# A change to a kernel

A Trainium2 kernel in raw Bass. Each change is traced through the code before it is run; then its result is given, and at the end why.

## The inputs

From the reference program:

~~~python
kernel_name = 'mk_decoder_postln_d1_seqx_r4_542f23'
~~~

The reference program's inputs, by name, type and shape:

~~~text
x: float32 [8, 512, 256]
ctx_1024: float32 [8, 512, 256]
L0_attn_Wqkv: float32 [256, 768]
L0_attn_Wout: float32 [256, 256]
L0_xattn_w_q: float32 [256, 256]
L0_xattn_b_q: float32 [256]
L0_xattn_w_k: float32 [256, 256]
L0_xattn_b_k: float32 [256]
L0_xattn_w_v: float32 [256, 256]
L0_xattn_b_v: float32 [256]
L0_xattn_w_o: float32 [256, 256]
L0_xattn_b_o: float32 [256]
L0_ffn_gate_w: float32 [8, 256]
L0_ffn_we_gate: float32 [8, 256, 256]
L0_ffn_we_up: float32 [8, 256, 256]
L0_ffn_we_down: float32 [8, 256, 256]
L0_ffn_ws_gate: float32 [512, 256]
L0_ffn_ws_up: float32 [512, 256]
L0_ffn_ws_down: float32 [256, 512]
~~~

## The kernel

This version passes the check below. Parts that the changes do not touch are left out, as marked.

~~~python
import concourse.bass as bass
from concourse import mybir
from contextlib import ExitStack
from dataclasses import dataclass, field
import numpy as np
F32 = mybir.dt.float32
F32R = mybir.dt.float32r
ALU = mybir.AluOpType
ACT = mybir.ActivationFunctionType
AX = mybir.AxisListType
P = 128
B, T, D = 8, 512, 256
# ... lines 13 to 18 left out
NSC, RING = 3, 4
SKIP_AT, SKIP = 13, 2
LEAD = 7
# ... lines 22 to 24 left out
STEPS = NG * TT
# ... lines 26 to 41 left out
        12: [("ln1", 1, -3), ("xt", 0, -1)], 13: [("nm1", 0, -2)], 14: [("xt", 1, -1)], 15: [("q", 0, 1)],
    },
    SECOND: {
        0: [("qf", 0, 1), ("k", 0, 1)], 1: [("nm1", 1, -2), ("ot0", 0, 0)], 2: [("kf", 0, 1), ("ot0", 1, 0), ("q", 1, 1)],
        3: [("ot0", 2, 0), ("k", 1, 1)], 4: [("qf", 1, 1), ("ot0", 3, 0)], 5: [("nm1", 2, -2), ("kf", 1, 1), ("v", 0, 1)],
        6: [("nt0", 0, 0), ("x1b", 0, -1)], 7: [("nt0", 1, 0)], 8: [("w0", 0, 0)], 9: [("nm1", 3, -2), ("w0", 1, 0)],
        10: [("v", 1, 1), ("ln0", 0, 0)], 11: [("ln0", 1, 0)], 12: [("c", 0, -1)], 13: [("nm0", 0, 1)], 15: [("cq", 0, -1)],
    },
}
S0 = {
    0: [("qf", 0, 1), ("k", 0, 1)], 1: [("nm0", 1, 0)], 2: [("kf", 0, 1), ("q", 1, 1)], 3: [("k", 1, 1)], 4: [("qf", 1, 1)],
    5: [("nm0", 2, 0), ("kf", 1, 1), ("v", 0, 1)], 9: [("nm0", 3, 0)], 10: [("v", 1, 1)], 11: [("x", 0, 2)], 13: [("nm0", 0, 1)],
    15: [("q", 0, 2)],
}
S1 = {
    0: [("qf", 0, 2), ("k", 0, 2)], 1: [("nm0", 1, 1), ("ot0", 0, 0)], 2: [("kf", 0, 2), ("ot0", 1, 0), ("q", 1, 2)],
    3: [("ot0", 2, 0), ("k", 1, 2)], 4: [("qf", 1, 2), ("ot0", 3, 0)], 5: [("nm0", 2, 1), ("kf", 1, 2), ("v", 0, 2)],
    6: [("nt0", 0, 0)], 7: [("nt0", 1, 0)], 8: [("w0", 0, 0)], 9: [("nm0", 3, 1), ("w0", 1, 0)], 10: [("v", 1, 2), ("ln0", 0, 0)],
    11: [("ln0", 1, 0)], 12: [("c", 0, 0), ("xt", 0, 0)], 13: [("nm0", 0, 2)], 14: [("xt", 1, 0)], 15: [("cq", 0, 0)],
}
S2 = {
    0: [("ck", 0, 0)], 1: [("nm0", 1, 2), ("ot0", 0, 1)], 2: [("ot0", 1, 1), ("cq", 1, 0)],
    3: [("ot0", 2, 1), ("ck", 1, 0)], 4: [("ot0", 3, 1), ("cv", 0, 0)], 5: [("nm0", 2, 2), ("cv", 1, 0)], 6: [("nt0", 0, 1), ("x1b", 0, 0)],
    7: [("nt0", 1, 1)], 8: [("w0", 0, 1)], 9: [("nm0", 3, 2), ("w0", 1, 1)], 10: [("ln0", 0, 1)], 11: [("ln0", 1, 1), ("x", 0, 3)],
    12: [("xt", 0, 1)], 13: [("nm1", 0, 0)], 14: [("xt", 1, 1)], 15: [("q", 0, 3)],
}
S7 = {11: [("ln1", 0, -3), ("c", 0, -1)], 15: [("cq", 0, -1)]}
C5 = {
    0: [("ck", 0, 6)], 1: [("nm1", 1, 5), ("ot0", 0, 7)], 2: [("ot0", 1, 7), ("cq", 1, 6)],
    3: [("ot0", 2, 7), ("ck", 1, 6)], 4: [("ot0", 3, 7), ("cv", 0, 6)], 5: [("nm1", 2, 5), ("cv", 1, 6)], 6: [("nt0", 0, 7), ("x1b", 0, 6)],
    7: [("nt0", 1, 7)], 8: [("w0", 0, 7)], 9: [("nm1", 3, 5), ("w0", 1, 7)], 10: [("ln0", 0, 7)], 11: [("ln0", 1, 7), ("c", 0, 7)],
    12: [("xt", 0, 7)], 13: [("nm1", 0, 6)], 14: [("xt", 1, 7)], 15: [("cq", 0, 7)],
}
C6 = {
    0: [("ck", 0, 7)], 1: [("nm1", 1, 6), ("ot1", 0, 5)], 2: [("ot1", 1, 5), ("cq", 1, 7)],
    3: [("ot1", 2, 5), ("ck", 1, 7)], 4: [("ot1", 3, 5), ("cv", 0, 7)], 5: [("nm1", 2, 6), ("cv", 1, 7)], 7: [("nt1", 0, 5)],
    8: [("nt1", 1, 5)], 9: [("nm1", 3, 6), ("w1", 0, 5)], 10: [("w1", 1, 5)], 11: [("ln1", 0, 5)], 12: [("ln1", 1, 5)],
    13: [("nm1", 0, 7)], 14: [("x1b", 0, 7)],
}
AHEAD = 3
GATE = B + 3
C7 = {
    0: [("c", 0, B)], 1: [("nm1", 1, 7), ("ot1", 0, 6)], 2: [("ot1", 1, 6)], 3: [("ot1", 2, 6)], 4: [("ot1", 3, 6), ("c", 0, B + 1)],
    5: [("nm1", 2, 7)], 6: [("nt1", 0, 6)], 7: [("nt1", 1, 6)], 8: [("w1", 0, 6), ("c", 0, B + 2)],
    9: [("nm1", 3, 7), ("w1", 1, 6), ("c", 0, B + 3)], 10: [("xt", 0, B), ("ln1", 0, 6)], 11: [("xt", 1, B), ("ln1", 1, 6)], 12: [("xt", 0, B + 1)],
    13: [("xt", 1, B + 1)], 14: [("xt", 0, B + 2), ("x1b", 0, 8)], 15: [("xt", 1, B + 2)],
}
PER = {"q": 2, "k": 2, "v": 2, "ck": 2, "cv": 2, "xt": 2, "cq": 2, "nt0": 2, "nt1": 2, "w0": 2, "w1": 2,
       "ot0": TT, "ot1": TT, "nm0": NG, "nm1": NG, "x": 1, "c": 1}
AFTER_ACT = ("ck", "cq", "xt", "nt0", "nt1")
SPLIT = ("q", "k", "ck", "cq", "xt", "nt0", "nt1", "nm0", "nm1", "x", "c")
def exists(b):
    return not isinstance(b, int) or 0 <= b < B
def shifted(table, k):
    return {s: [(kind, n, k + off) for kind, n, off in table[s] if exists(k + off)] for s in table}
@dataclass
class Half:
    name: str
    table: dict
    before: object
    cur: tuple = None
    nxt: tuple = None
    prv: tuple = None
    older: tuple = None
    tail: tuple = None
    k: object = None
    loads: dict = field(default_factory=dict)
    own: dict = field(default_factory=dict)
    cross: dict = field(default_factory=dict)
    stacks: dict = field(default_factory=dict)
    result: dict = field(default_factory=dict)
    clear: object = None
    def behind(self, s):
        if s:
            return [(*t, self.slots) for t in self.table.get(s - 1, [])]
        return [(*t, self.before.slots) for t in self.before.table.get(STEPS - 1, [])] if self.before else []
    def maxima(self, s):
        if s >= STEPS - LEAD:
            inst, first = self.nxt, TT * (s - (STEPS - LEAD))
        else:
# ... lines 122 to 128 stand in the diff
                users += [None] * SKIP
            for j in range(HG):
                if turn:
                    users.append(("max", *turn[j]))
                users += [t for t in self.table.get(s, []) if is_job(t[0]) and j == job_at(t[0])]
        return users
    def owners(self):
        last = self.before.owners() if self.before else [None] * RING
        for i, user in enumerate(self.ring_users(), self.base):
            last[i % RING] = user or last[i % RING]
        return last
    @property
    def base(self):
        if self.name in ("first", "second") or not self.before:
            return 0
        return (self.before.base + len(self.before.ring_users())) % RING
    @property
    def slots(self):
        return {u[0:2] if u[0] != "max" else ("max", u[1][0], u[2]): i % RING
                for i, u in enumerate(self.ring_users(), self.base) if u}
def is_job(kind):
    return kind in PER and kind not in ("x", "c")
def job_at(kind):
    return NM_AT if kind in ("nm0", "nm1") else JOB_AT
BANK_AT = {(SELF, 0): 1, (SELF, 1): 2, (CROSS, B - 2): 2, (CROSS, B - 1): 0}
def score_bank(inst, n):
    at = inst[0] if not isinstance(inst[1], int) else BANK_AT.get(inst, inst[0])
    return (n + at) % NSC
def previous(inst):
    a, b = inst
    if a == SELF:
        before = (CROSS, b - 3) if exists(b - 3) else (SELF, b - 1)
    else:
        before = (SELF, b + LAG) if exists(b + LAG) else (CROSS, b - 1)
    return alive(before)
def values_room(inst):
    return 2 if isinstance(inst[1], int) and inst in ((SELF, 1), (CROSS, B - 2)) else inst[0]
def alive(inst):
    return inst if exists(inst[1]) else None
def stacks_of(cur, nxt, prv):
    return {0: (cur, prv, 3), 4: (nxt, cur, 0), 8: (nxt, cur, 1), 12: (nxt, cur, 2)}
def first(k, before=None):
    cur, nxt, prv = alive((SELF, k)), alive((CROSS, k - 2)), alive((CROSS, k - 3))
    return Half("first", shifted(TASKS[FIRST], k), before, cur, nxt, prv, alive((SELF, k - 1)), prv,
                k=k, loads={2: [("x", k + 1), ("xin", k)]}, cross={1: (k - 2, 0), 6: (k - 2, 1)},
                stacks=stacks_of(cur, nxt, prv), result={14: k - 3}, clear=k)
def second(k, before=None):
    cur, nxt, prv = alive((CROSS, k - 2)), alive((SELF, k + 1)), alive((SELF, k))
    return Half("second", shifted(TASKS[SECOND], k), before, cur, nxt, prv, alive((CROSS, k - 3)), prv,
                k=k, loads={2: [("c", k - 1)]}, own={3: (k + 1, 0), 7: (k + 1, 1)}, stacks=stacks_of(cur, nxt, prv))
def before_loop():
    lead = first(-1)
    lead.loads, lead.clear = {}, None
    own = second(-1, lead)
    own.loads = {8: [("x", 1)]}
    own.table = {**own.table, 11: [("x", 0, 1)], 15: [("q", 0, 1)]}
    s0, s1, s2, c0 = (SELF, 0), (SELF, 1), (SELF, 2), (CROSS, 0)
    own0 = Half("own0", S0, own, s0, s1, None, None, None, loads={2: [("xin", 0), ("x", 2)]}, own={3: (1, 0), 7: (1, 1)},
                stacks=stacks_of(s0, s1, None), clear=0)
    own1 = Half("own1", S1, own0, s1, s2, s0, None, s0, loads={2: [("c", 0)], 11: [("xin", 1)]}, own={3: (2, 0), 7: (2, 1)},
                stacks=stacks_of(s1, s2, s0), clear=1)
    own2 = Half("own2", S2, own1, s2, c0, s1, s0, s1, loads={2: [("x", 3)], 11: [("xin", 2)]}, cross={1: (0, 0), 6: (0, 1)},
                stacks=stacks_of(s2, c0, s1), clear=2)
    out = second(2, own2)
    out.older = s1
    return [lead, own, own0, own1, own2, out]
def behind_loop():
    s7, c4, c5, c6, c7 = (SELF, B - 1), (CROSS, B - 4), (CROSS, B - 3), (CROSS, B - 2), (CROSS, B - 1)
    seventh = first(B - 1, second(B - 2))
    seventh.table = {**seventh.table, **shifted(S7, B - 1)}
    seventh.loads[2].append(("c", B - 2))
    fifth = Half("cross5", C5, seventh, c5, c6, s7, c4, s7, loads={2: [("c", B - 1)]}, cross={1: (B - 2, 0), 6: (B - 2, 1)},
                 stacks=stacks_of(c5, c6, s7))
    sixth = Half("cross6", C6, fifth, c6, c7, c5, s7, c5, loads={9: [("ahead", 0)], 12: [("ahead", 1), ("ahead", 2)]},
                 cross={1: (B - 1, 0), 6: (B - 1, 1)},
                 stacks=stacks_of(c6, c7, c5), result={14: B - 3})
    last = Half("cross7", C7, sixth, c7, None, c6, c5, c6, loads={0: [("ahead", 3)]}, stacks={0: (c7, c6, 3)}, result={14: B - 2})
    post = Half("post", shifted(TASKS[FIRST], B + 2), last, None, None, c7, c6, c7, result={14: B - 1})
    return [seventh, fifth, sixth, last, post]
def upto(kind, b, n):
# ... lines 209 to 215 left out
def attention_phase(nc, x, xT, cT, w_att, tables, b_cols, bo_rows, x2, hbm_self, hbm_cross, slots_x, sums,
# ... lines 217 to 221 left out
    with ExitStack() as ctx:
# ... lines 223 to 262 left out
        ps_ring = ctx.enter_context(nc.psum_tensor("ps_ring", [P, RING, T], F32))
# ... lines 264 to 284 left out
        def every_period(eng, half):
            for h in before_loop():
                half(h)
            for k in range(3, B - 1):
                half(first(k, second(k - 1)))
                half(second(k, first(k)))
# ... lines 291 to 667 left out
        def _(dve):
# ... lines 669 to 776 left out
            def half(h):
                slots = h.slots
                for s in range(STEPS):
                    turn = h.maxima(s)
# ... lines 781 to 786 left out
                    for kind, n, b, of in behind:
                        if kind not in ("nm0", "nm1") and not (turn and kind in AFTER_ACT):
                            task(kind, n, b, of.get((kind, n)))
                    for j in range(HG):
                        if j == 1 and turn:
# ... lines 792 to 798 left out
                        if turn:
                            inst, n = turn[j]
# ... lines 801 to 805 left out
        def _(pe):
# ... lines 807 to 835 left out
            def turn(n, slot, src):
                for t in range(TT):
                    ins = nc.tensor.transpose(bank(slot)[:, P * t:P * t + P], src[:, t, P * n:P * n + P], ident[:, :])
                return ins
            def job(kind, n, b, slot):
# ... lines 841 to 855 left out
                elif kind in ("nt0", "nt1"):
                    a = kind[2]
                    pe.wait_ge(read[f"ot{a}"], upto(f"ot{a}", b, TT - 1))
                    ins = turn(n, slot, on)
# ... lines 860 to 863 left out
                elif kind == "xt" and is_ahead(b):
                    pe.wait_ge(in_sem["xin"], (b + 1) * 16)
                    ins = turn(n, slot, rows_ahead(b - B))
                elif kind == "xt":
                    pe.wait_ge(ln_done[SELF], b * TT + TT)
                    ins = turn(n, slot, x1)
# ... lines 870 to 929 left out
            def half(h):
# ... lines 931 to 934 left out
                owners, slots = (h.before.owners() if h.before else [None] * RING), h.slots
# ... lines 936 to 940 left out
                for s in range(STEPS):
                    turn = h.maxima(s)
                    for j in range(HG):
# ... lines 944 to 950 left out
                        if turn:
                            inst, n = turn[j]
# ... lines 953 to 970 left out
I = 256
# ... lines 972 to 1018 left out
    step(v.tensor_reduce(mx, logits, axis=AX.X, op=ALU.max))
    v.tensor_tensor(shifted, logits, wide(mx), ALU.subtract).then_inc(shift_done, 1)
    eng.wait_ge(rexp_done, i + 1)
    step(v.tensor_reduce(total_e, e, axis=AX.X, op=ALU.add))
    step(v.reciprocal(inv, total_e))
    step(v.tensor_tensor(s, e, wide(inv), ALU.mult))
    step(v.tensor_reduce(top1, s, axis=AX.X, op=ALU.max))
    step(v.tensor_tensor(eq, s, wide(top1), ALU.is_equal))
    step(v.tensor_tensor(cand, eq, number, ALU.mult))
    step(v.tensor_reduce(j1, cand, axis=AX.X, op=ALU.min))
    step(v.tensor_tensor(one, number, wide(j1), ALU.is_equal))
    step(v.scalar_tensor_tensor(out=rest, in0=one, scalar=-2.0, in1=s, op0=ALU.mult, op1=ALU.add))
    step(v.tensor_reduce(top2, rest, axis=AX.X, op=ALU.max))
    step(v.tensor_tensor(eq, rest, wide(top2), ALU.is_equal))
    step(v.tensor_tensor(cand, eq, number, ALU.mult))
    step(v.tensor_reduce(j2, cand, axis=AX.X, op=ALU.min))
# ... lines 1035 to 1037 left out
def moe_phase(nc, x2, slots_x, sums, w_moe, out, x2_out, rooms, banks, held, made):
    with ExitStack() as ctx:
# ... lines 1040 to 1050 left out
        before = sb("before", [P, P], BF16)
# ... lines 1052 to 1104 left out
        def by_pairs(eng, count, body, unit=1):
# ... lines 1106 to 1109 left out
            if count > 4 * unit:
                with eng.Fori(1, count // (2 * unit) - 1) as k:
                    pair(k)
            pair(count // (2 * unit) - 1)
# ... lines 1114 to 1601 left out
            moments(B - 2)
            last_moments()
        @block.tensor
        def _(pe):
            def products(o, pairs):
                parts = ((HI, HI), (HI, LO), (LO, HI))
                for n, (l, r) in enumerate(pairs):
                    for k, (a, b) in enumerate(parts):
                        ins = nc.tensor.matmul(o, l(a), r(b), start=(n == 0 and k == 0),
                                               stop=(n == len(pairs) - 1 and k == len(parts) - 1))
                return ins
            def turn(i, f):
                if f == 0:
                    pe.wait_ge(x_in[i % HELD], 16 * (i // HELD + 1))
                after(pe, xlo_done, (i - AHEAD) * FC + f)
                for t in range(TT):
                    ins = nc.tensor.transpose(ps_t[:, 0, P * t:P * t + P], xin[:, i % HELD, t, P * f:P * f + P],
                                              ident[:, :])
                ins.then_inc(xt_done, 1)
            def count(i):
                pe.wait_ge(step_done, i * ROUTE_STEPS + SELECTED)
                nc.tensor.matmul(counts[:, :, :], before[:, :], sel[:, :, :], start=True, stop=False)
                for d in range(1, TT + 1):
                    ins = nc.tensor.matmul(counts[:, d:, :], ones[:, :], sel[:, 0:TT + 1 - d, :], start=False,
                                           stop=(d == TT))
                ins.then_inc(cnt_done, 1)
            def gate_or_up(j, c, kind):
                i, n = JOBS[j]
                read = h_done if kind else silu_done
                if j == LATE:
                    pe.wait_ge(read, of_chunk(CHUNKS - 2 + c))
                elif j:
                    pe.wait_ge(read, of_job(j - 1, c))
                products(ps_gu[:, 2 * c + kind, :],
                         [(lambda a, f=f: weights[n][:, a, kind, f, P * c:P * c + P], lambda b, f=f: xf[:, i, b, f, :])
                          for f in range(FC)]).then_inc(gu_done, 1)
            def gate_up(j, c):
                for kind in range(2):
                    gate_or_up(j, c, kind)
            def down_pair(j, pair):
                i, n = JOBS[j]
                if pair == 0:
                    pe.wait_ge(hlo_done, of_job(j, IC - 1))
                if j == LATE:
                    pe.wait_ge(ym_done, out_of_chunk(CHUNKS - 2 + pair, CT - 1))
                elif j:
                    pe.wait_ge(ym_done, out_of_job(j - 1, pair))
                for half in range(2):
                    t = P * (2 * pair + half)
                    ins = products(ps_dn[:, pair, D * half:D * half + D],
                                   [(lambda a, c=c: hf[:, j % 2, a, c, t:t + P], lambda b, c=c: weights[n][:, b, 2, c, :])
                                    for c in range(IC)])
                ins.then_inc(dn_done, 1)
            def down(j):
                for pair in range(2):
                    down_pair(j, pair)
            def score(i):
                after(pe, xlo_done, (i - AHEAD) * FC + FC)
                products(ps_t[0:NE, 0, :], [(lambda a, f=f: wg[:, a, f, :], lambda b, f=f: xf[:, i, b, f, :])
                                            for f in range(FC)]).then_inc(products_done, 1)
            def turn_logits(i):
                pe.wait_ge(kept_done, i + 1)
                after(pe, ready, i + 2)
                for t in range(TT):
                    ins = nc.tensor.transpose(logits[:, t, :], by_expert[:, P * t:P * t + P], ident[0:NE, 0:NE])
                ins.then_inc(logits_done, 1)
            def turn_ahead(i):
                pe.wait_ge(kept_done, i)
                turn(i, 0)
            score(1)
            gate_or_up(1, 0, 0)
            pe.wait_ge(consts, 7)
            pe.wait_ge(w_lo, 1)
            count(0)
            gate_or_up(1, 0, 1)
            gate_or_up(1, 1, 0)
            turn_logits(1)
            gate_or_up(1, 1, 1)
            score(2)
            down(0)
# ... lines 1682 to 1688 stand in the diff
                gate_or_up(i, 1, 0)
                count(i)
                gate_or_up(i, 1, 1)
                if i + 1 < B:
                    score(i + 1)
                down_pair(i - 1, 0)
                if i + 2 < B:
                    turn_ahead(i + 2)
                if i + 1 < B:
                    turn_logits(i + 1)
                down_pair(i - 1, 1)
            def chunk_turn(g, p, c, e):
                pe.wait_ge(xs_in[c], 16 * (e + 1))
                if is_chunk(g - 2):
                    pe.wait_ge(xlo_done, TURNS + g - 1)
                else:
                    pe.wait_ge(xlo_done, TURNS)
                    pe.wait_ge(ready, B + 2)
                for f in range(FC):
                    for t in range(CT):
                        at = CH * f + P * t
                        ins = nc.tensor.transpose(ps_t[:, p, at:at + P], xs[:, c, t, P * f:P * f + P], ident[:, :])
                ins.then_inc(xt_done, 1)
            def chunk_down(g, p, at):
                pe.wait_ge(hlo_done, of_chunk(g))
                if is_chunk(g - 2):
                    pe.wait_ge(ym_done, out_of_chunk(g - 2, CT - 1))
                else:
                    pe.wait_ge(ym_done, out_of_job(LATE - 1, g))
                for t in range(CT):
                    ins = products(ps_dn[:, p, D * t:D * t + D],
                                   [(lambda a, c=c: hf[:, p, a, c, P * t:P * t + P], lambda b, c=c: weights[at][:, b, 2, c, :])
                                    for c in range(IC)])
                ins.then_inc(dn_done, 1)
            def chunk(kk, j):
                g, p, at = chunk_of(kk, j), j % 2, 2 + j // NCH
                if is_chunk(g + 1):
                    chunk_turn(g + 1, 1 - p, (j + 1) % NCH, 2 * kk + (j + 1) // NCH)
                pe.wait_ge(xlo_done, TURNS + g + 1)
                if j % NCH == 0:
                    pe.wait_ge(w_lo, 2 * kk + j // NCH + NSHARED + 1)
                for kind in range(2):
                    pe.wait_ge(h_done if kind else silu_done, of_chunk(g - 2))
                    for c in range(IC):
                        ins = products(ps_gu[:, 2 * p + kind, CH * c:CH * c + CH],
                                       [(lambda a, f=f: weights[at][:, a, kind, f, P * c:P * c + P],
                                         lambda b, f=f: xf[:, B - 2 + p, b, f, 0:CH]) for f in range(FC)])
                    ins.then_inc(gu_done, 1)
                if is_chunk(g - 1):
                    chunk_down(g - 1, 1 - p, 2 + (j - 1) % (2 * NCH) // NCH)
            pe.wait_ge(w_lo, 2)
            for j in range(B, LATE):
                for c in range(IC):
                    gate_up(j, c)
                down(j - 1)
            chunk_turn(0, 0, 0, 0)
            down(LATE - 1)
            by_pairs(pe, CHUNKS, chunk, NCH)
            gate_up(LATE, 0)
            chunk_down(CHUNKS - 1, (CHUNKS - 1) % 2, 3)
            gate_up(LATE, 1)
            for j in range(LATE + 1, NJ):
                for c in range(IC):
                    gate_up(j, c)
                down(j - 1)
            down(NJ - 1)
SCRATCH = {"x2": [TOKENS + CAP, D], "hbm_self": [FC, P, SLOTS, T], "hbm_cross": [FC, P, SLOTS, T],
           "slots_x": [CHUNKS, P, CT, ROW], "sums": [TOKENS + CAP, D]}
BANKS = {"ps_gu": 4, "ps_dn": 2, "ps_t": 2}
def banks_ahead(nc):
    with ExitStack() as ctx:
        return [ctx.enter_context(nc.psum_tensor(name, [P, n, T], F32)) for name, n in BANKS.items()]
HELD_ROOMS = {"ident": [P, P], "wg": [P, 2, FC, NE], "wgraw": [P, FC, NE], "idx": [P, 2, TT, NE], "tok": [P, TT, 1],
              "spare": [P, NCH, CT, 1], "by_expert": [NE, T], "r4": [P, 8, TT, 1], "r32": [P, 9, TT, NE],
              "choice": [P, 2, TT, NE], "sel": [P, TT + 1, NE]}
HELD_TYPES = {"wg": F32R, "sel": BF16}
def program(nc, ap, scratch, out):
    with ExitStack() as ctx:
        x2_out = ctx.enter_context(nc.semaphore("x2_out"))
        made = [ctx.enter_context(nc.semaphore(n)) for n in ("gu_done", "products_done", "kept_done", "logits_done", "shift_done", "rexp_done", "step_done")]
# ... lines 1769 to 1819 left out
~~~

## The check

Each version is built for the chip and then run in the instruction-level simulator with its race detector on. The run must end, and the outputs must be finite and agree with the reference within bounds. A version can fail by a data race, a semaphore race, a deadlock, NaN or inf, wrong values, a read of memory that it has not written, or a refusal by the build. The simulator fills memory that was never written with NaN and refuses most reads of bytes that still belong to an earlier tile.

## Change 1, to the kernel above

~~~diff
--- before.py
+++ after.py
@@ -122,7 +122,7 @@
             inst, first = self.cur, TT * (s + LEAD)
         return [(inst, n) for n in range(first, first + TT)] if inst and first < NMAX else []
     def ring_users(self):
-        users = []
+        users = [None] * (RING - 1) if (self.name, self.k) == ("first", -1) else []
         for s in range(STEPS):
             turn = self.maxima(s)
             if self.name == "second" and s == SKIP_AT:
@@ -1682,7 +1682,16 @@
             turn_ahead(AHEAD)
             count(1)
             turn_logits(2)
-            for i in range(2, B):
+            gate_up(2, 0)
+            gate_up(2, 1)
+            turn(3, 1)
+            down_pair(1, 0)
+            count(2)
+            down_pair(1, 1)
+            score(3)
+            turn_ahead(4)
+            turn_logits(3)
+            for i in range(3, B):
                 gate_up(i, 0)
                 if i + 1 < B:
                     turn(i + 1, 1)
~~~

### Trace

1. The diff, hunk by hunk.
 - Hunk 1, `ring_users`: the list starts with `RING - 1` = 3 `None` entries only when `(self.name, self.k) == ("first", -1)`. It touches slot numbers in `ps_ring` (`RING` = 4 banks), `owners()`, `slots` and any `base` derived from the list's length.
 - Hunk 2, tensor queue of `moe_phase`: trip i = 2 is taken out of `for i in range(2, B)` and written out in another order. It touches `ps_gu`, `ps_dn`, `ps_t`, `counts`, `logits`, and the order of increments of `gu_done`, `xt_done`, `dn_done`, `cnt_done`, `products_done` and `logits_done`.

2. Which half gets the padding? `before_loop` makes `lead = first(-1)` with `k=k`, so k = -1. The loop halves are `first(k, ...)` with k from 3, and behind the loop k = B - 1 = 7. "own0", "post" and the rest have other names. `every_period` uses Python `range`, so the comparison is between plain integers. Only `lead` is altered.

3. What does `lead` put into the ring? `shifted` keeps entries with -1 + off >= 0. Of the printed rows only `15: [("q", 0, 1)]` survives, as ("q", 0, 0). Rows 0 to 11 of `FIRST` are left out. `maxima` gives nothing: `cur` is `alive((SELF, -1))` = None and `nxt` is `alive((CROSS, -3))` = None. On the printed rows the list was [q], slot 0; it is now [None, None, None, q], slot 3.

4. Do later halves shift? `base` returns 0 for "first" and "second", so `own = second(-1, lead)` stays at 0. own0 takes `own.base + len(own.ring_users())`, and own's list is unchanged. No slot after `lead` moves.

5. Do writer, reader and next user agree on slot 3? The writer uses `owners, slots = ..., h.slots`. The reader in the next half uses `behind(0)`, which hands over `self.before.slots`. Both come from the same `ring_users`. `owners()` also enumerates that list, so `last[3]` is q and `last[0..2]` stay None.
 In own the jobs with b >= 0 start as k0 (step 0) slot 0, q1 (step 2) slot 1, k1 (step 3) slot 2, v0 (step 5) slot 3. Formerly k0 had q as owner; now v0 has it. A wait moves from step 0 to step 5. The q read belongs to `behind(0)` of own, before v0's place, so the moved wait does not point at later work.

6. Could the lost wait of k0 on q expose a bank? k0 goes to bank 0 while q is read from bank 3. The Trainium skill on PSUM says different banks do not collide and that each 2 KiB bank is separate; a slot is T = 512 fp32 = 2 KiB. Is slot 3 otherwise busy during `lead`? Any set-up use of `ps_ring` lies in omitted lines; nothing printed touches bank 3 earlier. The None entries are skipped by `if u` in `slots` and by `user or last[...]` in `owners`.

7. Hunk 2, contents first. The old trip at i = 2 was gate_up(2,0), turn(3,1), gate(2,1), count(2), up(2,1), score(3), down_pair(1,0), turn_ahead(4), turn_logits(3), down_pair(1,1). The new list is gate_up(2,0), gate_up(2,1), turn(3,1), down_pair(1,0), count(2), down_pair(1,1), score(3), turn_ahead(4), turn_logits(3). Each call appears once, and the loop goes on at 3. B = 8 made every `if` of that trip true, so nothing is lost.

8. Does any counting semaphore change meaning? `gu_done` is still raised in the order (2,0) gate, (2,0) up, (2,1) gate, (2,1) up. `dn_done` comes as pair 0, pair 1. `xt_done` comes for (3,1) and then (4,0). `cnt_done`, `products_done` and `logits_done` get one call each. The order inside every kind is kept, so no threshold is met by a different product.

9. PSUM `ps_t` bank 0 is shared by `turn` and `score`. Order: turn(3,1) after `xlo_done` 1; score(3) after `xlo_done` 2, so the transposed block has been consumed; turn_ahead(4) after `kept_done` 4, so score(3) has been copied. The sequence is as before, each with its wait. `counts` and `logits`: count(2) still precedes turn_logits(3), which waits for `kept_done` 4 and `ready` 5; count(2) waits for `2 * ROUTE_STEPS + SELECTED`. The skill says matmuls complete in program order, so TensorE against itself is ordered here, where every stationary operand starts at partition 0 and no two row tiles meet in a bank.

10. `ps_gu`: gate(2,1) writes bank 2 after `silu_done` of_job(1,1), up(2,1) bank 3 after `h_done` of_job(1,1). The waits are inside `gate_or_up` and move with it. `ps_dn`: down_pair(1,p) waits `hlo_done` of_job(1, IC-1) (at pair 0, which still precedes pair 1) and `ym_done` out_of_job(0,p). No write lost a guard. `hf[:, 1]` is read by down_pair(1,·); job 3, the next user of that half, needs gate_up(3,·), which still follows both pairs.

11. Can the order close a cycle? Three new precedences exist.
 - up(2,1) now stands before turn(3,1) and count(2), so h(1,1) must not wait on either. Its inputs, gate(1,1) and up(1,1), were issued before score(2).
 - down_pair(1,0) stands before count(2) and score(3), so hlo(1) and ym(0,0) must not wait on those.
 - down_pair(1,1) stands before score(3) and turn_logits(3), so ym(0,1) must not sit behind the copy of score(3) on its engine.
 By data, none does: down(0) is issued complete before turn_ahead(3), and hlo(1) follows h(1,1).

12. The remaining danger is program order on the strict FIFO queues of the consumers, in omitted lines 1114 to 1601. The printed prologue gives partial evidence: `gate_or_up(1, 1, 1)` comes before `score(2)`, and `down(0)`, both pairs, comes before `count(1)`. So at i = 1 the consumers already finish h(0,1) and hlo(0) without count(1). The same pattern one index later is what the new trip asks. For ym(0,1) before score(3), the printed lines give no matching case; its product is issued before count(1), a whole trip earlier.

13. Operands: no new shape, dtype or buffer appears, and `xf[:, 2]` low parts are covered by score(2)'s `xlo_done` wait earlier on the queue. turn(3,1) has f = 1; its load wait was made at f = 0 in turn_ahead(3).

14. Weighing: the slot move is consistent between writer, reader and owner, and the reordered trip keeps each kind's order and guards. The riskiest new access is down_pair(1,1)'s write to `ps_dn[:, 1]` before score(3), closed against a race by `pe.wait_ge(ym_done, out_of_job(j - 1, pair))`. What could still go wrong is a deadlock if the unseen consumers evacuate ym(0,1) or make h(1,1) behind count(2), score(3) or turn(3,1). No printed line shows that. The forecast is a pass, with deadlock as the second guess.

Verdict before the run: it passes the check (chance of passing: 74 in 100).

### Result

The version passed the check.

## Why change 1 passed

A near version failed with a data race:

~~~text
PsumBankConflict: PSUM bank conflict (core 0): Activation READ(ps_ring) and the earlier DVE READ(ps_ring) both use PSUM bank 6, partitions 0-31, and nothing orders them: the earlier instruction is DVE instruction #411 and engine Activation is only synchronized with DVE instructions through #408.
Prior Instruction I-6236 : DVE TensorReduce wait:S[smax0]>=220 out=[dt.float32@nm_set+21:[[32, 128], [1, 1]]] in=[dt.float32@ps_ring_set+1024:[[2048, 128], [1, 512]]] op=AluOpType.max axis=AxisListType.X negate=True  update:S[max0]++1
[cut]
~~~

From that version to this one:

~~~diff
--- before.py
+++ after.py
@@ -123,5 +123,5 @@
         return [(inst, n) for n in range(first, first + TT)] if inst and first < NMAX else []
     def ring_users(self):
-        users = [] if self.before else [None] * (RING - 1)
+        users = [None] * (RING - 1) if (self.name, self.k) == ("first", -1) else []
         for s in range(STEPS):
             turn = self.maxima(s)
@@ -1683,5 +1683,14 @@
             count(1)
             turn_logits(2)
-            for i in range(2, B):
+            gate_up(2, 0)
+            gate_up(2, 1)
+            turn(3, 1)
+            down_pair(1, 0)
+            count(2)
+            down_pair(1, 1)
+            score(3)
+            turn_ahead(4)
+            turn_logits(3)
+            for i in range(3, B):
                 gate_up(i, 0)
                 if i + 1 < B:
~~~

The easiest place to break is the ring padding, because halves are built twice. `every_period` runs `half(first(k, second(k - 1)))` and `half(second(k, first(k)))`: each neighbour passed as `before` is a fresh object that has no `before` of its own. `behind(0)` takes its slots from `self.before.slots`, and `owners()` also asks that copy.

The near version padded by `[] if self.before else [None] * (RING - 1)`. A half being run in the loop has a `before` and stays unpadded. Its copy, asked for slots by the next half, got three `None` entries, so its slots came out 3 higher modulo 4. Jobs of the last step were then read from, and waited for in, another slot than the one written.

The message fits. The DVE `TensorReduce` reads `ps_ring_set+1024`, which is slot 2 (1024 / 512), while an Activation read of the same bank is unordered with it. The Activation instruction is cut, so a read through a shifted slot is likely rather than named. The other differing hunk does not touch `ps_ring`.

Here `(self.name, self.k) == ("first", -1)` pads by identity. Every copy of a half gives the same list, and only `lead` moves: its printed q goes from slot 0 to slot 3, for writer and reader alike. The rule comes from the code; the conflict comes from the message.

The trace in hindsight. Steps 2, 4 and 5 decided it: only `lead` is padded, no later base moves, and both sides use one `ring_users`. They did not name the copies built without `before`, which is where the near version broke.

Step 11 is false in "Three new precedences exist": gate(2,1), formerly after turn(3,1), now also precedes it, and down_pair(1,1), formerly after turn_ahead(4), now precedes that as well. The three items list six pairs; with these two there are eight.

Step 12 goes too far in "The same pattern one index later is what the new trip asks": in the prologue score(2) stands before down(0), while the new trip puts down_pair(1,0) before score(3), so hlo(1) before score(3) has no matching case there either.

Step 13 is false in "covered by score(2)'s `xlo_done` wait": that threshold is (2 - 3) * FC + FC = 0, so it demands no increment; what prepares `xf[:, 2]` is not printed.

Steps 3, 6 and 12 rested partly on left-out lines. The pass settles step 12's deadlock doubt and step 6's doubt about earlier use of bank 3 for the simulator's run only; a chip is not run.

To carry over. When a slot numbering is computed from an object that is rebuilt as a neighbour, check that the new condition gives the same answer for every copy, above all where it tests a link such as `before` that the copies lack.
